# A change to a kernel

A Trainium2 kernel in raw Bass. Each change is traced through the code before it is run; then its result is given, and at the end why.

## The inputs

The reference program's inputs, by name, type and shape:

~~~text
x: float32 [3125, 256]
src: int32 [100000]
dst: int32 [100000]
edge_attr_3: float32 [100000, 3]
edge_attr_4: float32 [100000, 4]
edge_attr_8: float32 [100000, 8]
edge_weight: float32 [100000]
L0_gnn_W6: float32 [256, 256]
L0_gnn_b6: float32 [256]
L0_gnn_W7: float32 [256, 256]
L0_gnn_b7: float32 [256]
L0_gnn_Wp: float32 [256, 256]
L0_gnn_bp: float32 [256]
L1_gnn_w1_s: float32 [64, 64]
L1_gnn_w1_v: float32 [64, 64]
L1_gnn_wsc_s: float32 [64, 64]
L1_gnn_wsc_v: float32 [64, 64]
L1_gnn_w2_s: float32 [128, 64]
L1_gnn_w2_v: float32 [128, 64]
L1_gnn_fc_w1: float32 [8, 64]
L1_gnn_fc_w2: float32 [64, 64]
L1_gnn_fc_w3: float32 [64, 256]
L1_gnn_g_s: float32 [64]
L1_gnn_g_v: float32 [64]
L2_gnn_W: float32 [256, 256]
L2_gnn_a_src: float32 [8, 32]
L2_gnn_a_dst: float32 [8, 32]
L2_gnn_edge_W: float32 [256, 3]
L2_gnn_edge_b: float32 [256]
L2_gnn_bias: float32 [256]
L3_gnn_W: float32 [256, 256]
L3_gnn_b: float32 [256]
~~~

## The kernel

This version passes the check below. Parts that the changes do not touch are left out, as marked.

~~~python
from contextlib import ExitStack
import numpy as np
import concourse.bass as bass
from concourse import mybir
F32, I32, BF16 = mybir.dt.float32, mybir.dt.int32, mybir.dt.bfloat16
ALU, ACT, AX = mybir.AluOpType, mybir.ActivationFunctionType, mybir.AxisListType
def up(n, m):
    return -(-n // m) * m
P = 128
N, E, D = 3125, 100000, 256
NB = -(-N // P)
NPAD = NB * P
LAST = N - (NB - 1) * P
BJ = 16
EJ = up(-(-E // P), BJ)
EF = E - (P - 1) * EJ
PADS = EJ - EF
SUB = 32
NBD = NPAD // SUB
H, HD = 8, 32
MUL = 64
NCD = up((E + (P - 1) * -(-N // SUB)) // P, 16)
GS = 2
NUS = up((E + (GS * P - 1) * NB) // (GS * P), 16)
NCS = NUS * GS
RD, RS = 8, 16
D_IDX, D_DL, D_W, D_EA, D_ONE, D_DL32 = 0, 1, 2, 3, 6, 7
S_IDX, S_SL, S_SH, S_EA = 0, 1, 2, 6
TW = D + H
BIG = float(2.0 ** 100)
EPS0, EPS1 = 1e-12, 1e-5
class Signal:
    def __init__(self, sem):
        self.s, self.base = sem, 0
    def n(self, k):
        return self.base + k
    def over(self, k):
        self.base += k
class Slots:
    def __init__(self, sems):
        self.sems, self.base = sems, [0] * len(sems)
    def s(self, c, ring):
        return self.sems[c % ring]
    def n(self, c, ring):
        return self.base[c % ring] + 16 * (c // ring + 1)
    def over(self, items, ring):
        for c in range(items):
            self.base[c % ring] += 16
class Numbers:
    def __init__(self, eng, regs, row, top):
        self.eng, self.regs, self.row, self.top, self.first = eng, regs, row, top, None
    def at(self, i):
        if self.first != i // 16:
            self.first = i // 16
            self.eng.load(self.regs, self.row[0:1, self.first * 16:self.first * 16 + 16])
        return self.eng.snap(self.regs[i % 16], min_val=0, max_val=self.top)
def program(nc, t, out):
    with ExitStack() as ctx:
        v, a, pe, g, sp = nc.vector, nc.scalar, nc.tensor, nc.gpsimd, nc.sync
        known = {}
        def signal(name):
            if name not in known:
                known[name] = Signal(ctx.enter_context(nc.semaphore(name)))
            return known[name]
        def again(old, count):
            new = Signal(old.s)
            new.over(old.base + count)
            return new
        def slots(name, n):
            return Slots([ctx.enter_context(nc.semaphore(f"{name}{k}")) for k in range(n)])
        def dram(name, shape, dt=F32):
            return nc.dram_tensor(name, shape, dt, kind="Internal").ap()
        def sb(name, width, dt=F32, parts=P):
            return ctx.enter_context(nc.sbuf_tensor(name, [parts, width], dt))[:, :]
        ps = [ctx.enter_context(nc.psum_tensor(f"bank{i}", [P, 512], F32))[:, :] for i in range(8)]
        rec_d_dram, rec_s_dram = dram("rec_d", (P * NCD + PADS, RD)), dram("rec_s", (P * NCS + PADS, RS))
        key_dram = [dram(f"key_dram{k}", (EJ, P)) for k in range(2)]
        x_table, h6_table = dram("x_table", (NPAD, TW)), dram("h6_table", (NPAD, D))
# ... lines 79 to 84 left out
        JD, JS = up(NCD, P) // P, up(NUS, P) // P
# ... lines 86 to 104 left out
        def cut(buf, at, n, *dims):
            r = buf[:, at:at + n]
            if len(dims) == 2:
                r = r.rearrange("p (a b) -> p a b", a=dims[0])
            if len(dims) == 3:
                r = r.rearrange("p (a b c) -> p a b c", a=dims[0], b=dims[1])
            return r
        def lanes(col, n, k):
            return col.rearrange("p (n o) -> p n o", o=1).to_broadcast([col.shape[0], n, k])
        def rows(row, n, k):
            return row.rearrange("p (o k) -> p o k", o=1).to_broadcast([row.shape[0], n, k])
        def two(name):
            return t[name].rearrange("(k p) n -> p k n", p=P)
        def everywhere(name, n):
            return t[name].rearrange("(o n) -> o n", o=1).to_broadcast([P, n])
        def by_rank(table):
            rows_in = table.shape[0] - PADS
            return table[0:rows_in].rearrange("(p c) r -> p (c r)", p=P)
        v_step, a_step = signal("vector_step"), signal("scalar_step")
        def then_v(ins):
            ins.then_inc(v_step.s, 1)
            v_step.over(1)
            v.wait_ge(v_step.s, v_step.n(0))
        def then_a(ins):
            ins.then_inc(a_step.s, 1)
            a_step.over(1)
            a.wait_ge(a_step.s, a_step.n(0))
        met = signal("engines_met")
        def meet():
            for eng in (v, a, pe, g):
                eng.drain().then_inc(met.s, 1)
            for eng in (v, a, pe, g, sp):
                eng.wait_ge(met.s, met.n(4))
            met.over(4)
        def registers(eng, name):
            return [eng.alloc_register(f"{name}{i}") for i in range(16)]
        regs_v, regs_v2, regs_t = registers(v, "block_v"), registers(v, "block_v2_"), registers(pe, "block_t")
        made, number_made, consts = signal("pool_made"), signal("numbers_counted"), signal("constants")
        src_in, dst_in, w_in, prefilled = signal("src_in"), signal("dst_in"), signal("w_in"), signal("prefilled")
        attrs_in, attrs_staged = signal("attrs_in"), signal("attrs_staged")
        keys_ready, key_turned, key_kept, key_out = (signal("keys_ready"), signal("key_turned"), signal("key_kept"),
                                                     signal("key_out"))
        counted_hot, counted_used = signal("counted_hot"), signal("counted_used")
        totals, offsets_in, start_ready = signal("totals"), signal("offsets_in"), signal("start_ready")
        ranked_hot, prefix_done, prefix_kept = signal("ranked_hot"), signal("prefix_done"), signal("prefix_kept")
        lanes_turned, lanes_hot = signal("lanes_turned"), signal("lanes_hot")
        picks_done, bcast_used = signal("picks_done"), signal("bcast_used")
        rows_ready, fields_staged = signal("rows_ready"), signal("fields_staged")
        bcast_in = slots("bcast_in", 2)
        numbers_ready, numbers_out, numbers_in = signal("numbers_ready"), signal("numbers_out"), signal("numbers_in")
        scattered_s, scattered_d, deg_kept = signal("scattered_s"), signal("scattered_d"), signal("degrees_kept")
        src_i = idx_s[:, 0:EJ]
        at = [0]
        def take(width, dt=F32):
            r = big[:, at[0]:at[0] + width]
            at[0] += width
            assert at[0] <= big.shape[1]
            return r.bitcast(dt) if dt != F32 else r
        dst_i, w_raw = take(EJ, I32), take(EJ)
        key_f = [take(EJ) for _ in range(2)]
        key_lo = [take(EJ // 2, BF16) for _ in range(2)]
        key_hi = [take(EJ // 2, BF16) for _ in range(2)]
        LW, HW = BJ * P // 2, (BJ * NB + 1) // 2
        WW = (BJ * 3 * NB + 1) // 2
        hot_lo = [take(LW, BF16).rearrange("p (j k) -> p j k", j=BJ) for _ in range(2)]
        hot_hi = [take(HW, BF16)[:, 0:BJ * NB].rearrange("p (j k) -> p j k", j=BJ) for _ in range(2)]
        hot_w = [take(WW, BF16)[:, 0:BJ * 3 * NB].rearrange("p (j s k) -> p j s k", j=BJ, s=3) for _ in range(2)]
        cnt_lo = [take(LW, BF16).rearrange("p (j k) -> p j k", j=BJ) for _ in range(2)]
        cnt_hi = [take(HW, BF16)[:, 0:BJ * NB].rearrange("p (j k) -> p j k", j=BJ) for _ in range(2)]
        snap = [take((BJ + 1) * NB).rearrange("p (j k) -> p j k", j=BJ + 1) for _ in range(2)]
        row_of = [take(EJ, I32) for _ in range(2)]
        QUARTERS = 4
        EH = EJ // QUARTERS
# ... lines 178 to 180 left out
        w_part = rec_d[:, EH * 15:EH * 15 + 3 * EJ // 2].bitcast(BF16).rearrange("p (s j) -> p s j", s=3)
        stage_s = acc[:, 0:EJ * RS].rearrange("p (j r) -> p j r", r=RS)
        stage_d = x[:, 0:EJ * RD].rearrange("p (j r) -> p j r", r=RD)
        bcast = [cut(ring, k * BJ * P, BJ * P, BJ, P) for k in range(2)]
        o = 2 * BJ * P
# ... lines 186 to 199 left out
        HT = BJ // 2
        lane_hot = [cut(wts, k * HT * P, HT * P, HT, P) for k in range(2)]
        lower, left = wts[:, 2 * HT * P:2 * HT * P + P], wts[:, 0:EJ]
        ident_b = wts[:, 2 * HT * P + P:2 * HT * P + P + P // 2].bitcast(BF16)
        hot_bank = [ps[bank].bitcast(BF16) for bank in (1, 7)]
        ones, before, before32 = small[:, 0:P], small[:, P:2 * P], small[:, 2 * P:3 * P]
        iota_b = small[:, 3 * P:3 * P + P // 2].bitcast(BF16)
        o = 3 * P + P // 2
        nodes, start = small[:, o:o + NB], small[:, o + NB:o + 2 * NB]
        o += 2 * NB
        units, firsts = small[:, o:o + NBD], small[:, o + NBD:o + 2 * NBD]
        units_i = small[:, o + 2 * NBD:o + 3 * NBD].bitcast(I32)
        assert o + 3 * NBD <= small.shape[1]
        pad_s, pad_d = sl_s[:, 0:NCS], norm[:, 0:NCD]
        counted = ring[:, 0:JD * NBD]
        number_s, number_d = deg_d[:, 0:JS], deg_d[:, JS:JS + JD]
        bucket_of, bucket_i = ring[:, 1000:1000 + JD], ring[:, 1100:1100 + JD].bitcast(I32)
        bucket_i32, block_i = ring[:, 1200:1200 + JD].bitcast(I32), ring[:, 1300:1300 + JD].bitcast(I32)
        DIN = 9600
        NBATCH = EJ // BJ
        def prepare_pool():
            g.iota(iota, [[1, P]], base=0, channel_multiplier=0,
                   allow_small_or_imprecise_dtypes=True).then_inc(made.s, 1)
            g.iota(lane, [[0, 1]], base=0, channel_multiplier=1,
                   allow_small_or_imprecise_dtypes=True).then_inc(made.s, 1)
            g.memset(pad_s, 0.0).then_inc(made.s, 1)
            g.memset(pad_d, 0.0).then_inc(made.s, 1)
            g.wait_ge(made.s, 4)
            g.memset(pad_s.rearrange("p (c r) -> p c r", r=RS)[:, :, S_SL], -1.0).then_inc(made.s, 1)
            g.memset(pad_d.rearrange("p (c r) -> p c r", r=RD)[:, :, D_DL], -1.0).then_inc(made.s, 1)
            g.memset(pad_d.rearrange("p (c r) -> p c r", r=RD)[:, :, D_DL32], -1.0).then_inc(made.s, 1)
            g.iota(number_s, [[1, JS]], base=0, channel_multiplier=JS,
                   allow_small_or_imprecise_dtypes=True).then_inc(number_made.s, 1)
            g.iota(number_d, [[1, JD]], base=0, channel_multiplier=JD,
                   allow_small_or_imprecise_dtypes=True).then_inc(number_made.s, 1)
            g.wait_ge(prefilled.s, 32)
            g.wait_ge(attrs_staged.s, 4 * QUARTERS)
            g.wait_ge(fields_staged.s, 1)
            for k, (stage, table, landed) in enumerate(((stage_s, rec_s_dram, scattered_s),
                                                        (stage_d, rec_d_dram, scattered_d))):
                for j in range(EJ):
                    if j % BJ == 0:
                        g.wait_ge(rows_ready.s, k * NBATCH + j // BJ + 1)
                    g.indirect_dma_start(
                        out=table, out_offset=bass.IndirectOffsetOnAxis(ap=row_of[k][:, j:j + 1], axis=0),
                        in_=stage[:, j, :], in_offset=None).then_inc(landed.s, 16)
        def lane_rows(name, j0, nj):
            inner = 1 if len(t[name].shape) == 1 else t[name].shape[1]
            flat = t[name] if inner == 1 else t[name].rearrange("e k -> (e k)")
            whole = flat[0:127 * EJ * inner].rearrange("(p n) -> p n", p=127)[:, j0 * inner:(j0 + nj) * inner]
            last = flat[127 * EJ * inner:E * inner].rearrange("(p n) -> p n", p=1)
            parts = [(0, whole[0:112]), (112, whole[112:127])]
            if j0 < EF:
                parts.append((127, last[:, j0 * inner:min(j0 + nj, EF) * inner]))
            return parts
        def load_lanes(buf, name, j0, nj, landed):
            for p0, part in lane_rows(name, j0, nj):
                sp.dma_start(buf[p0:p0 + part.shape[0], 0:part.shape[1]], part).then_inc(landed.s, 16)
        def prepare_sync():
            sp.wait_ge(consts.s, 1)
            load_lanes(src_i, "src", 0, EJ, src_in)
            load_lanes(dst_i, "dst", 0, EJ, dst_in)
            load_lanes(w_raw, "edge_weight", 0, EJ, w_in)
            sp.wait_ge(made.s, 7)
            sp.dma_start(rec_d_dram[0:P * NCD].rearrange("(p n c) r -> p n (c r)", p=P, n=RD),
                         rows(pad_d, RD, NCD)).then_inc(prefilled.s, 16)
            sp.dma_start(rec_s_dram[0:P * NCS].rearrange("(p n c) r -> p n (c r)", p=P, n=RS),
                         rows(pad_s, RS, NCS)).then_inc(prefilled.s, 16)
            for part in range(QUARTERS):
# ... lines 269 to 289 left out
            kept = ((bucket_i[:, 0:JS], blk_s_dram, blk_s_row, P * JS), (bucket_i32, b32_dram, b32_row, P * JD),
                    (block_i, blk_d_dram, blk_d_row, P * JD))
            for n, (buf, table, row, length) in enumerate(kept):
                sp.wait_ge(numbers_ready.s, n + 1)
                sp.dma_start(table, buf).then_inc(numbers_out.s, 16)
                sp.wait_ge(numbers_out.s, 16 * (n + 1))
                sp.dma_start(row[0:1, 0:length], table.rearrange("(o p) j -> o (p j)", o=1)).then_inc(numbers_in.s, 16)
        def prepare_scalar():
            a.wait_ge(consts.s, 2)
            a.wait_ge(w_in.s, 48)
            landed = 0
            for part in range(QUARTERS):
                js = slice(part * EH, (part + 1) * EH)
                landed += 16 * 3 * (3 if part * EH < EF else 2)
                a.wait_ge(attrs_in.s, landed)
                a.copy(stage_s[:, js, S_SH:S_SH + 4], ea4_raw).then_inc(attrs_staged.s, 1)
                a.copy(stage_s[:, js, S_EA:S_EA + 8], ea8_raw).then_inc(attrs_staged.s, 1)
                a.copy(stage_d[:, js, D_EA:D_EA + 3], ea3_raw).then_inc(attrs_staged.s, 1)
                a.copy(stage_d[:, js, D_W], w_raw[:, js]).then_inc(attrs_staged.s, 1)
            for k in range(2):
                for b in range(NBATCH):
# ... lines 311 to 321 left out
        def count_tensor(k, b):
            at_b = k * NBATCH + b
            pe.wait_ge(counted_hot.s, at_b + 1)
            for q in range(BJ):
                ins = pe.matmul(ps[0][:, k * NB:(k + 1) * NB], cnt_lo[at_b % 2][:, q, :], cnt_hi[at_b % 2][:, q, :],
                                start=(b == 0 and q == 0), stop=(b == NBATCH - 1 and q == BJ - 1))
            ins.then_inc(counted_used.s, 1)
        def start_tensor(k):
            pe.wait_ge(totals.s, k + 1)
            pe.matmul(ps[0][:, 4 * NB:5 * NB], before32 if k else before, nodes, start=True, stop=True)
            if k == 0:
                pe.matmul(ps[0][:, 5 * NB:6 * NB], ones, nodes, start=True, stop=True).then_inc(offsets_in.s, 1)
            else:
                pe.matmul(ps[0][:, 5 * NB:9 * NB], ones, firsts[:, 0:4 * NB], start=True, stop=True
                          ).then_inc(offsets_in.s, 1)
            pe.wait_ge(start_ready.s, k + 1)
# ... lines 338 to 362 left out
        def pick_tensor(k, b):
            at_b = k * NBATCH + b
            pe.wait_ge(prefix_kept.s, at_b + 1)
            if at_b >= 2:
                pe.wait_ge(rows_ready.s, at_b - 1)
            for half in range(2):
                pe.wait_ge(lanes_hot.s, 2 * at_b + half + 1)
                for q in range(half * HT, (half + 1) * HT):
                    ins = pe.matmul(ps[4 + at_b % 2][:, q * NB:(q + 1) * NB], lane_hot[half][:, q - half * HT, :],
                                    snap[at_b % 2][:, q, :], start=True, stop=True)
                ins.then_inc(picks_done.s, 1)
# ... lines 374 to 393 left out
        def field(out_f, key, shift, mask):
            then_v(v.tensor_scalar(tmp_i, key, shift, mask, ALU.logical_shift_right, ALU.bitwise_and))
            then_v(v.tensor_copy(out_f, tmp_i))
        def count_vector(k, b):
            js, at_b = slice(b * BJ, (b + 1) * BJ), k * NBATCH + b
            if at_b >= 2:
                v.wait_ge(counted_used.s, at_b - 1)
            v.tensor_tensor(cnt_lo[at_b % 2], rows(iota_b, BJ, P), lanes(key_lo[k][:, js], BJ, P), ALU.is_equal)
            v.tensor_tensor(cnt_hi[at_b % 2], rows(iota_b[:, 0:NB], BJ, NB), lanes(key_hi[k][:, js], BJ, NB),
                            ALU.is_equal).then_inc(counted_hot.s, 1)
# ... lines 404 to 469 left out
        def degrees_vector(k, deg):
            then_v(v.tensor_reduce(deg[:, 0:NB], ps[6][:, k * P:k * P + 3 * NB].rearrange("p (s b) -> p b s", s=3),
                                   AX.X, ALU.add))
        def bucket_numbers(nb, j, number, ends, out_i):
            c3 = counted[:, 0:j * nb].rearrange("p (j b) -> p j b", j=j)
            then_v(v.tensor_tensor(c3, rows(ends, j, nb), lanes(number, j, nb), ALU.is_le))
            then_v(v.tensor_reduce(bucket_of[:, 0:j], c3, AX.X, ALU.add))
            return v.tensor_scalar(out_i[:, 0:j], bucket_of[:, 0:j], float(nb - 1), None, ALU.min)
        def prepare_vector():
# ... lines 479 to 481 left out
            v.drain().then_inc(consts.s, 1)
            v.memset(stage_s[:, :, 14:16], 0.0)
            v.memset(stage_d[:, :, D_ONE], 1.0)
            v.memset(ones, 1.0)
            then_v(v.memset(zeros, 0.0))
# ... lines 487 to 498 left out
            then_v(ins)
            for k, (key, landed) in enumerate(((src_i, src_in), (dst_i, dst_in))):
                v.wait_ge(landed.s, 48)
                v.tensor_copy(key_f[k], key).then_inc(keys_ready.s, 1)
                field(key_lo[k], key, 0, P - 1)
                field(key_hi[k], key, 7, (1 << 20) - 1)
            field(stage_s[:, :, S_SL], src_i, 0, P - 1)
            field(stage_d[:, :, D_DL], dst_i, 0, P - 1)
            field(stage_d[:, :, D_DL32], dst_i, 0, SUB - 1)
            v.tensor_copy(stage_s.bitcast(I32)[:, :, S_IDX], dst_i)
            v.tensor_copy(stage_d.bitcast(I32)[:, :, D_IDX], src_i)
            v.drain().then_inc(fields_staged.s, 1)
            for k in range(2):
# ... lines 512 to 548 left out
            degrees_vector(1, deg_d)
            v.drain().then_inc(deg_kept.s, 1)
        o = 0
        rec_b = cut(acc, o, 3 * P, 3, P)
# ... lines 553 to 559 left out
        RW = 16
        w_out = cut(acc, o, RW * D, RW, D)
        o += RW * D
        fc1 = cut(acc, o, 512, 4, P)
        o += 512
        fc2, fc3 = acc[:, o:o + P], acc[:, o + P:o + P + D]
        o += P + D
        assert o <= DIN
        fc_all = acc[:, o - 512 - P - D:o]
        din_t, din_row = ring[0:NB, 5200:5200 + P], acc[:, DIN:DIN + NPAD]
        fc_zeroed, fc_in, fc_scaled = signal("fc_zeroed"), signal("fc_in"), signal("fc_scaled")
        rec_b_in, w_stored = slots("rec_b_in", 3), slots("w_stored", 2)
        rec_turned, rec_kept = signal("rec_turned"), signal("rec_kept")
        first_done, first_act = signal("first_done"), signal("first_act")
        second_done, second_act = signal("second_done"), signal("second_act")
        third_done, w_kept = signal("third_done"), signal("w_kept")
        din_turned, din_ready = signal("din_turned"), signal("din_ready")
        din_out, din_in = signal("din_out"), signal("din_in")
        NG = NCS // 8
        def mlp_vector():
            v.wait_ge(scattered_s.s, 16 * EJ)
            v.memset(fc_all, 0.0).then_inc(fc_zeroed.s, 1)
            v.wait_ge(fc_in.s, 16 * 18)
            then_v(v.tensor_scalar(fc3, fc3, 0.125, None, ALU.mult))
            v.tensor_scalar(fc3[:, 2 * MUL:3 * MUL], fc3[:, 2 * MUL:3 * MUL], 0.5773502691896258, None,
                            ALU.mult).then_inc(fc_scaled.s, 1)
            v.wait_ge(din_turned.s, 1)
            v.tensor_copy(din_t, ps[4][0:NB, 0:P]).then_inc(din_ready.s, 1)
        def mlp_sync():
            sp.wait_ge(scattered_s.s, 16 * EJ)
            sp.wait_ge(fc_zeroed.s, 1)
            for k in range(8):
                sp.dma_start(fc1[k * RS + S_EA:k * RS + S_EA + 8, k // 2, (k % 2) * MUL:(k % 2) * MUL + MUL],
                             t["L1_gnn_fc_w1"]).then_inc(fc_in.s, 16)
            for k in range(2):
                sp.dma_start(fc2[k * MUL:(k + 1) * MUL, k * MUL:(k + 1) * MUL],
                             t["L1_gnn_fc_w2"]).then_inc(fc_in.s, 16)
                for to, part in enumerate((0, 2, 3, 1)):
                    sp.dma_start(fc3[k * MUL:(k + 1) * MUL, to * MUL:(to + 1) * MUL],
                                 t["L1_gnn_fc_w3"][:, part * MUL:(part + 1) * MUL]).then_inc(fc_in.s, 16)
            for n in range(NG + 2):
                if n < NG:
                    if n >= 3:
                        sp.wait_ge(rec_turned.s, n - 2)
                        sp.wait_ge(w_kept.s, 8 * (n - 2))
                    sp.dma_start(rec_b[:, n % 3, :], by_rank(rec_s_dram)[:, n * P:(n + 1) * P]
                                 ).then_inc(rec_b_in.s(n, 3), 16)
                i = n - 2
                if i >= 0:
                    sp.wait_ge(w_kept.s, 8 * (i + 1))
                    sp.dma_start(weights_dram[8 * i:8 * i + 8].rearrange("c p k -> p c k"),
                                 w_out[:, 8 * (i % 2):8 * (i % 2) + 8, :]).then_inc(w_stored.s(i, 2), 16)
            sp.wait_ge(din_ready.s, 1)
            sp.dma_start(din_dram, din_t).then_inc(din_out.s, 16)
            sp.wait_ge(din_out.s, 16)
            sp.dma_start(din_row, din_dram.rearrange("(o b) p -> o (b p)", o=1).to_broadcast([P, NPAD])
                         ).then_inc(din_in.s, 16)
        def mlp_tensor():
            pe.wait_ge(deg_kept.s, 1)
            pe.wait_ge(fc_scaled.s, 1)
            for n in range(8 * NG + 14):
# ... lines 621 to 646 left out
                if 0 <= c < NCS:
# ... lines 648 to 653 left out
                    pe.matmul(ps[5 + c % 3][:, 0:D], h2[half, i % 2, (k // 2) * P:(k // 2) * P + P],
                              fc3[half, :], start=True, stop=True).then_inc(third_done.s, 1)
            pe.wait_ge(deg_kept.s, 1)
            pe.wait_ge(second_act.s, NG)
            pe.transpose(ps[4][0:NB, 0:P], deg_d[:, 0:NB], ident).then_inc(din_turned.s, 1)
        def mlp_scalar():
            for n in range(8 * NG + 14):
                c = n - 5
                if c >= 0 and c % 8 == 0 and c // 8 < NG:
                    i = c // 8
                    a.wait_ge(rec_turned.s, i + 1)
                    if i >= 2:
                        a.wait_ge(first_done.s, i - 1)
                    a.copy(rec_t[:, i % 2, :], ps[0][:, 0:P]).then_inc(rec_kept.s, 1)
                c = n - 7
                if c >= 0 and c % 8 == 0 and c // 8 < NG:
                    i = c // 8
                    a.wait_ge(first_done.s, i + 1)
                    if i >= 2:
                        a.wait_ge(second_done.s, i - 1)
                    a.activation(h1[:, i % 2, :], ps[1], ACT.Silu, scale=float(1.0 / np.sqrt(8.0))
                                 ).then_inc(first_act.s, 1)
                c = n - 10
                if c >= 0 and c % 8 == 0 and c // 8 < NG:
                    i = c // 8
                    a.wait_ge(second_done.s, i + 1)
                    if i >= 2:
                        a.wait_ge(third_done.s, 8 * (i - 1))
                    a.activation(h2[:, i % 2, :], ps[4], ACT.Silu, scale=0.125).then_inc(second_act.s, 1)
                c = n - 14
                if 0 <= c < NCS:
                    i, k = c // 8, c % 8
                    a.wait_ge(third_done.s, c + 1)
                    if k == 0:
                        a.wait_ge(rec_b_in.s(i, 3), rec_b_in.n(i, 3))
                        if i >= 2:
                            a.wait_ge(w_stored.s(i, 2), w_stored.n(i, 2) - 16)
                    a.mul(w_out[:, c % RW, 0:2 * MUL], ps[5 + c % 3][:, 0:2 * MUL],
                          rec_b[:, i % 3, k * RS + S_SH:k * RS + S_SH + 1])
                    a.copy(w_out[:, c % RW, 2 * MUL:D], ps[5 + c % 3][:, 2 * MUL:D]).then_inc(w_kept.s, 1)
        prepare_pool()
        prepare_sync()
        prepare_scalar()
        prepare_tensor()
        prepare_vector()
        mlp_vector()
        mlp_sync()
        mlp_tensor()
        mlp_scalar()
        v.wait_ge(w_stored.s(NG - 2, 2), w_stored.n(NG - 2, 2))
        v.wait_ge(w_stored.s(NG - 1, 2), w_stored.n(NG - 1, 2))
        v.wait_ge(scattered_d.s, 16 * EJ)
        v.wait_ge(numbers_in.s, 48)
        meet()
        table_out, col_turned, col_kept = signal("table_out"), signal("col_turned"), signal("col_kept")
        col_product, col_ended = signal("col_product"), signal("col_ended")
        var_ready, root_ready = signal("var_ready"), signal("root_ready")
        table_ready, weights_in = signal("table_ready"), signal("weights_in")
        stats = ring[:, 5000:5000 + NB * 6].rearrange("p (b s) -> p b s", s=6)
        mv = ring[:, 5200:5200 + NB * 2].rearrange("p (b s) -> p b s", s=2)
        rstd = ring[:, 5300:5300 + NB]
        def root_scalar(buf):
            a.wait_ge(var_ready.s, var_ready.n(1))
            a.activation(buf, buf, ACT.Sqrt).then_inc(root_ready.s, 1)
            var_ready.over(1)
        def reciprocal_of_root(buf):
            v.wait_ge(root_ready.s, root_ready.n(1))
            root_ready.over(1)
            then_v(v.reciprocal(buf, buf))
        def layernorm_vector():
            for b in range(NB):
                ins = v.bn_stats(stats[:, b, :], x3[:, b, :])
            then_v(ins)
# ... lines 727 to 734 left out
            return ins
        def write_table(table, view):
            sp.wait_ge(table_ready.s, table_ready.n(1))
            sp.dma_start(table.rearrange("(b p) k -> p b k", p=P), view).then_inc(table_out.s, 16)
            table_ready.over(1)
            table_out.over(16)
        def load(buf, src):
            sp.dma_start(buf, src).then_inc(weights_in.s, 16)
            weights_in.over(16)
# ... lines 744 to 761 left out
        def linear_keep(b):
            a.wait_ge(col_turned.s, col_turned.n(b + 1))
            if b >= 4:
                a.wait_ge(col_product.s, col_product.n(b - 3))
            a.copy(turned[:, b % 4, :], ps[b % 4][:, 0:D]).then_inc(col_kept.s, 1)
        def linear_scalar():
            for b in range(NB):
                linear_keep(b)
        def linear_over():
            for s in (col_turned, col_kept, col_product, col_ended):
                s.over(NB)
        def relu_bias_vector(view, bias):
            for b in range(NB):
                v.wait_ge(col_product.s, col_product.n(b + 1))
                v.tensor_tensor(view[:, b, :], ps[4 + b % 4][:, 0:D], bias, ALU.add).then_inc(col_ended.s, 1)
                v.wait_ge(col_ended.s, col_ended.n(b + 1))
                ins = v.tensor_scalar(view[:, b, :], view[:, b, :], 0.0, None, ALU.max)
            return ins
        x_zeroed, x_in, rec_in = signal("x_zeroed"), signal("x_in"), signal("rec_in")
        hot_made, din_picked, normed = signal("hot_made"), signal("din_picked"), signal("normed")
        norm_squared, norm_rooted = signal("norm_squared"), signal("norm_rooted")
        weighed, summed, added = signal("weighed"), signal("summed"), signal("added")
        RG = 24
        gathered = slots("gathered", RG)
        w6, w7, wp = (cut(wts, k * 512, 512, 2, D) for k in range(3))
        b6, b7, bp = (wts[:, 1536 + k * D:1536 + (k + 1) * D] for k in range(3))
        staged = cut(big, 0, NB * TW, NB, TW)
        acc0 = cut(acc, 0, NB * D, NB, D)
        xg = cut(big, NB * TW, RG * TW, RG, TW)
        onehot = cut(ring, 0, 1024, 8, P)
        dst_hot = [cut(ring, 1024 * (1 + k), 1024, 8, P) for k in range(3)]
        picked = cut(ring, 4096, 8 * P, 8, P)
        din_e, root = small[:, 0:8], small[:, 16:32]
        def first_sync():
            load(w6, two("L0_gnn_W6"))
            load(w7, two("L0_gnn_W7"))
            load(wp, two("L0_gnn_Wp"))
            load(b6, everywhere("L0_gnn_b6", D))
            load(b7, everywhere("L0_gnn_b7", D))
            load(bp, everywhere("L0_gnn_bp", D))
            sp.dma_start(rec_d, by_rank(rec_d_dram)).then_inc(rec_in.s, 16)
            sp.wait_ge(x_zeroed.s, 1)
            sp.dma_start(x3[:, 0:NB - 1, :],
# ... lines 805 to 807 left out
        def first_pool():
            g.wait_ge(table_out.s, table_out.n(0))
            g.wait_ge(rec_in.s, 16)
            for c in range(NCD):
                if c >= RG:
                    g.wait_ge(summed.s, summed.n(c - RG + 1))
                g.indirect_dma_start(
                    out=xg[:, c % RG, :], out_offset=None, in_=x_table,
                    in_offset=bass.IndirectOffsetOnAxis(ap=recd3i[:, c, D_IDX:D_IDX + 1], axis=0)
                ).then_inc(gathered.s(c, RG), 16)
        def first_vector():
            v.memset(x, 0.0).then_inc(x_zeroed.s, 1)
# ... lines 820 to 827 left out
            for n in range(NCD + 16):
# ... lines 829 to 836 left out
                if 0 <= c < NCD:
# ... lines 838 to 844 left out
                    if c % 8 == 7:
# ... lines 846 to 848 left out
                        for k in range(8 * i, 8 * i + 8):
                            v.wait_ge(gathered.s(k, RG), gathered.n(k, RG))
                        r0, at8 = (8 * i) % RG, root[:, 8 * (i % 2):8 * (i % 2) + 8]
                        then_v(v.tensor_tensor(at8, xg[:, r0:r0 + 8, D], din_e, ALU.mult))
                        v.tensor_scalar(at8, at8, EPS0, None, ALU.add).then_inc(norm_squared.s, 1)
# ... lines 854 to 883 left out
        def first_tensor():
            for c in range(NCD):
                pe.wait_ge(gathered.s(c, RG), gathered.n(c, RG))
                pe.wait_ge(weighed.s, weighed.n(c + 1))
                if c >= 8:
                    pe.wait_ge(added.s, added.n(c - 7))
                pe.matmul(ps[c % 8][:, 0:D], onehot[:, c % 8, :], xg[:, c % RG, 0:D],
                          start=True, stop=True).then_inc(summed.s, 1)
        first_sync()
# ... lines 893 to 895 left out
        first_tensor()
        gathered.over(NCD, RG)
        weighed.over(NCD)
        summed.over(NCD)
# ... lines 900 to 902 left out
        def h6_vector():
            v.wait_ge(weights_in.s, weights_in.n(0))
            relu_bias_vector(h6, b6).then_inc(table_ready.s, 1)
# ... lines 906 to 914 left out
        hot4 = cut(ring, R2 * D, 512, 4, P)
        def gather_pool(slot, table, index, count, ring_len):
            g.wait_ge(table_out.s, table_out.n(0))
            for c in range(count):
                if c >= ring_len:
                    g.wait_ge(summed.s, summed.n(c - ring_len + 1))
                g.indirect_dma_start(
                    out=slot[:, c % ring_len, :], out_offset=None, in_=table,
                    in_offset=bass.IndirectOffsetOnAxis(ap=index(c), axis=0)).then_inc(gathered.s(c, ring_len), 16)
        def second_vector():
            then_v(v.memset(acc0, 0.0))
# ... lines 926 to 939 left out
        def second_tensor():
            for c in range(NCD):
                pe.wait_ge(gathered.s(c, R2), gathered.n(c, R2))
                pe.wait_ge(weighed.s, weighed.n(c + 1))
                if c >= 8:
                    pe.wait_ge(added.s, added.n(c - 7))
                pe.matmul(ps[c % 8][:, 0:D], hot4[:, c % 4, :], hg[:, c % R2, :],
                          start=True, stop=True).then_inc(summed.s, 1)
        gather_pool(hg, h6_table, lambda c: recd3i[:, c, D_IDX:D_IDX + 1], NCD, R2)
        second_vector()
        second_tensor()
        gathered.over(NCD, R2)
        weighed.over(NCD)
        summed.over(NCD)
# ... lines 954 to 961 left out
        def residual_vector():
            for b in range(NB):
                v.wait_ge(col_product.s, col_product.n(b + 1))
                v.tensor_tensor(x3[:, b, :], x3[:, b, :], ps[4 + b % 4][:, 0:D], ALU.add).then_inc(col_ended.s, 1)
                v.wait_ge(col_ended.s, col_ended.n(b + 1))
                ins = v.tensor_tensor(x3[:, b, :], x3[:, b, :], bp, ALU.add)
            then_v(ins)
# ... lines 969 to 984 left out
        def vector_parts(bank, b):
            for q in range(4):
                part = x3[:, b, 0:MUL] if q == 0 else x3[:, b, MUL + q - 1:4 * MUL:3]
                ins = pe.transpose(bank[0:MUL, q * P:(q + 1) * P], part, ident)
            return ins
        def parts_product(bank, at0, cols, weights):
            for q in range(4):
                w = weights[:, 0:MUL] if q == 0 else weights[:, MUL:2 * MUL]
                ins = pe.matmul(bank[:, at0 + q * MUL:at0 + (q + 1) * MUL], cols[0:MUL, q * P:(q + 1) * P], w,
                                start=True, stop=True)
            return ins
        def y_sync():
            sp.dma_start(big[:, 0:NCS * RS], by_rank(rec_s_dram)).then_inc(rec_in.s, 16)
            load(w1[:, 0:MUL], t["L1_gnn_w1_s"])
            load(w1[:, MUL:2 * MUL], t["L1_gnn_w1_v"])
            load(wsc[:, 0:MUL], t["L1_gnn_wsc_s"])
            load(wsc[:, MUL:2 * MUL], t["L1_gnn_wsc_v"])
            load(w2[:, 0:MUL], t["L1_gnn_w2_s"])
            load(w2[:, MUL:2 * MUL], t["L1_gnn_w2_v"])
            load(gain_s, everywhere("L1_gnn_g_s", MUL))
            load(gain_v, everywhere("L1_gnn_g_v", MUL))
            write_table(y_table, acc1[:, :, 0:D])
# ... lines 1007 to 1019 left out
        def y_scalar():
            for b in range(NB):
                a.wait_ge(col_turned.s, col_turned.n(b + 1))
                if b >= 2:
                    a.wait_ge(col_product.s, col_product.n(b - 1))
                a.copy(turned1[0:MUL, b % 2, :], ps[b % 2][0:MUL, :]).then_inc(col_kept.s, 1)
        def y_vector():
            v.wait_ge(rec_in.s, 32)
            v.tensor_copy(idx_s, recs3.bitcast(I32)[:, :, S_IDX])
            then_v(v.tensor_copy(sl_s, recs3[:, :, S_SL]))
            v.tensor_scalar(neg_sl, sl_s, -1.0, None, ALU.mult).then_inc(keys_kept.s, 1)
            for b in range(NB):
                v.wait_ge(col_product.s, col_product.n(b + 1))
                ins = v.tensor_scalar(acc1[:, b, 0:D], ps[2 + b % 2][:, 0:D], 0.125, None, ALU.mult)
                ins.then_inc(col_ended.s, 1)
            v.wait_ge(col_ended.s, col_ended.n(NB))
            v.drain().then_inc(table_ready.s, 1)
            v.wait_ge(weights_in.s, weights_in.n(0))
# ... lines 1038 to 1044 left out
        RY = 7
# ... lines 1046 to 1054 left out
        assert o <= ring.shape[1]
        w_rows_in = slots("w_rows_in", W1)
        oh1 = [cut(wts, 1408 + 512 * k, 512, 4, P) for k in range(2)]
        scaled_y, reduced, dotted = signal("scaled_y"), signal("reduced"), signal("dotted")
        mixed, mids_v, mids_g = signal("mixed"), signal("mids_v"), signal("mids_g")
        def third_sync():
            for c in range(NCS):
                if c >= W1:
                    sp.wait_ge(mixed.s, c - W1 + 1)
                sp.dma_start(w_rows[:, c % W1, :], weights_dram[c]).then_inc(w_rows_in.s(c, W1), 16)
        def vector_part(eng, c):
            m = mid[:, c % 2, :]
            vec = m[:, 0:3 * P].rearrange("p (d s u) -> p d s u", d=3, s=2)
            return eng.tensor_tensor(vec[:, :, 0, :], rows(m[:, 512:576], 3, MUL),
                                     lanes(recs3[:, c, S_SH + 1:S_SH + 4], 3, MUL), ALU.mult)
        def third_pool():
            for n in range(NCS + 6):
                if n < NCS:
                    if n >= RY:
                        g.wait_ge(mixed.s, n - RY + 1)
                    g.indirect_dma_start(
                        out=yg[:, n % RY, MUL:], out_offset=None, in_=y_table,
                        in_offset=bass.IndirectOffsetOnAxis(ap=idx_s[:, n:n + 1], axis=0)
                    ).then_inc(gathered.s(n, RY), 16)
                c = n - 6
                if c >= 0 and c % 2:
# ... lines 1081 to 1084 left out
        def third_scalar():
            a.wait_ge(keys_kept.s, 1)
            for n in range(NCS + 7):
                c = n - 7
                if c >= 0:
                    y = yg[:, c % RY, MUL:]
                    a.wait_ge(gathered.s(c, RY), gathered.n(c, RY))
                    if c >= 2:
                        a.wait_ge(reduced.s, c - 1)
# ... lines 1094 to 1261 left out
        def attention_tensor():
            pe.wait_ge(weights_in.s, weights_in.n(0))
            for ki in range(2):
                for ko in range(2):
                    ins = pe.transpose(ps[4 + ki][:, ko * P:(ko + 1) * P], w_att[:, ko, ki * P:(ki + 1) * P], ident)
            ins.then_inc(att_turned.s, 1)
            pe.wait_ge(att_kept.s, 1)
            linear_tensor(x3, w_att_t)
        def attention_scalar():
            for n in range(NB + 3):
                if n < NB:
                    linear_keep(n)
                b = n - 3
                if b >= 0:
                    a.wait_ge(col_product.s, col_product.n(b + 1))
                    if b >= 1:
                        a.wait_ge(col_ended.s, col_ended.n(b))
                    a.copy(hsrc[:, b, 0:D], ps[4 + b % 4][:, 0:D])
                    a.copy(hdst[:, b, 0:D], ps[4 + b % 4][:, 0:D]).then_inc(heads_kept.s, 1)
# ... lines 1281 to 1325 left out
        RB = 16
# ... lines 1327 to 1334 left out
        def logits_sync():
            for c in range(NCD):
                sp.wait_ge(gathered.s(c, R3), gathered.n(c, R3))
                sp.dma_start(rows_spill[c], ag[:, c % R3, 0:D]).then_inc(spill.s(c, R3), 16)
        def masked_part(eng, c):
            k = c % 4
            return eng.tensor_tensor(spread[:, k, :].rearrange("p (h n) -> p h n", h=H), rows(miss[:, k, :], H, SUB),
                                     lanes(alpha[:, c, :], H, SUB), ALU.add)
        def logits_pool():
            for n in range(NCD + 11):
                if n < NCD:
# ... lines 1346 to 1348 left out
                    g.indirect_dma_start(
                        out=ag[:, n % R3, :], out_offset=None, in_=att_table,
                        in_offset=bass.IndirectOffsetOnAxis(ap=recd3i[:, n, D_IDX:D_IDX + 1], axis=0)
                    ).then_inc(gathered.s(n, R3), 16)
                c = n - 11
                if c >= 0 and c % 4 == 3:
# ... lines 1355 to 1360 left out
        def one_hots_scalar(i, hot):
            for k in range(4):
                ins = a.activation(hot[:, k, :], iota, ACT.Abs, bias=neg_dl[:, 4 * i + k:4 * i + k + 1])
            then_a(ins)
            a.activation(hot, hot, ACT.Relu, bias=1.0, scale=-1.0).then_inc(hot_made.s, 1)
        def keep_turned_hots(i):
            a.copy(oh2_t[:, 4 * (i % 2):4 * (i % 2) + 4, :].rearrange("p k e -> p (k e)"),
                   ps[0]).then_inc(turned_kept.s, 1)
# ... lines 1369 to 1395 left out
        def turn_hots(i, hot):
            for k in range(4):
                ins = pe.transpose(ps[0][:, k * P:(k + 1) * P], hot[:, k, :], ident)
            ins.then_inc(hot_turned.s, 1)
# ... lines 1400 to 1440 left out
        def logits_vector():
            blk = Numbers(v, regs_v, b32_row, NBD - 1)
            for n in range(NCD + 21):
                c = n - 9
                if 0 <= c < NCD:
                    hd = ps[1 + c % 3]
                    v.wait_ge(heads_done.s, heads_done.n(c + 1))
                    v.wait_ge(enc_kept.s, c + 1)
                    v.wait_ge(gathered.s(c, R3), gathered.n(c, R3))
                    if c >= 2:
                        v.wait_ge(reduced_heads.s, c - 1)
# ... lines 1452 to 1528 left out
        def sums_sync():
            for c in range(NCD):
                if c >= RB:
                    sent = msgs_g if c % 2 else msgs_v
                    sp.wait_ge(sent.s, sent.n((c - RB) // 2 + 1))
                sp.dma_start(hs[:, c % RB, :], rows_spill[c]).then_inc(spill.s(c, RB), 16)
        def weighted_rows(eng, c):
            eng.wait_ge(exps.s, exps.n(c // 4 + 1))
            eng.wait_ge(spill.s(c, RB), spill.n(c, RB))
            if c >= 8:
                eng.wait_ge(summed.s, summed.n(c - 7))
            return eng.tensor_tensor(msg[:, c % 8, 0:D].rearrange("p (h d) -> p h d", h=H),
                                     hs[:, c % RB, :].rearrange("p (h d) -> p h d", h=H),
                                     lanes(msg[:, c % 8, D:TW], H, HD), ALU.mult)
        def sums_pool():
            for c in range(1, NCD, 2):
                weighted_rows(g, c).then_inc(msgs_g.s, 1)
# ... lines 1546 to 1635 left out
        def attention_end_vector():
            then_v(v.tensor_scalar(den, hsrc[:, :, D:TW], 1e-10, None, ALU.max))
            then_v(v.reciprocal(den, den))
            for b in range(NB):
                o2 = hsrc[:, b, 0:D]
                v.tensor_tensor(o2.rearrange("p (h d) -> p h d", h=H), o2.rearrange("p (h d) -> p h d", h=H),
                                lanes(den[:, b, :], H, HD), ALU.mult)
                then_v(v.tensor_tensor(x3[:, b, :], x3[:, b, :], bias, ALU.add))
                ins = v.tensor_tensor(x3[:, b, :], x3[:, b, :], o2, ALU.add)
            then_v(ins)
            layernorm_vector()
# ... lines 1647 to 1656 left out
        def scaled_vector():
            v.tensor_scalar(dinv, deg_d[:, NB:2 * NB], 1.0, None, ALU.add).then_inc(var_ready.s, 1)
            reciprocal_of_root(dinv)
            v.wait_ge(weights_in.s, weights_in.n(0))
            for b in range(NB):
                v.wait_ge(col_product.s, col_product.n(b + 1))
                v.tensor_tensor(scaled[:, b, :], ps[4 + b % 4][:, 0:D], b3, ALU.add).then_inc(col_ended.s, 1)
                v.wait_ge(col_ended.s, col_ended.n(b + 1))
                ins = v.tensor_scalar(scaled[:, b, :], scaled[:, b, :], dinv[:, b:b + 1], None, ALU.mult)
            ins.then_inc(table_ready.s, 1)
            then_v(v.memset(acc0, 0.0))
# ... lines 1668 to 1683 left out
        def fourth_tensor():
            for c in range(NCS):
                u = c // GS
                pe.wait_ge(hot_made.s, hot_made.n(c + 1))
                pe.wait_ge(gathered.s(c, R4), gathered.n(c, R4))
                if c % GS == 0 and u >= 4:
                    pe.wait_ge(added.s, added.n(u - 3))
                pe.matmul(ps[4 + u % 4][:, 0:D], oh4[:, c % 4, :], sg[:, c % R4, :],
                          start=(c % GS == 0), stop=(c % GS == GS - 1)).then_inc(summed.s, 1)
        def end_vector():
            v.wait_ge(added.s, added.n(NUS))
            for b in range(NB):
                then_v(v.tensor_tensor(acc0[:, b, :], acc0[:, b, :], scaled[:, b, :], ALU.add))
                ins = v.scalar_tensor_tensor(out=x3[:, b, :], in0=acc0[:, b, :], scalar=dinv[:, b:b + 1],
                                             in1=x3[:, b, :], op0=ALU.mult, op1=ALU.add)
            then_v(ins)
            layernorm_vector()
            v.drain().then_inc(table_ready.s, 1)
        def end_sync():
            sp.wait_ge(table_ready.s, table_ready.n(1))
            sp.dma_start(out[0:(NB - 1) * P, :].rearrange("(b p) k -> p b k", p=P),
                         x3[:, 0:NB - 1, :]).then_inc(stored.s, 16)
            sp.dma_start(out[(NB - 1) * P:N, :], x3[0:LAST, NB - 1, :]).then_inc(stored.s, 16)
            sp.wait_ge(stored.s, 32)
# ... lines 1708 to 1725 left out
        for eng in (v, a, pe, g):
            eng.wait_ge(stored.s, 32)
class Marks(dict):
    pass
_INS = ['x', 'src', 'dst', 'edge_attr_3', 'edge_attr_4', 'edge_attr_8', 'edge_weight', 'L0_gnn_W6', 'L0_gnn_b6',
# ... lines 1731 to 1734 left out
def kernel(**inputs):
# ... lines 1736 to 1739 left out
    for name in _INS:
        arr = np.ascontiguousarray(inputs[name])
        arrays[f"in_{name}"] = arr
        tensors[name] = nc.dram_tensor(f"in_{name}", arr.shape, mybir.dt.from_np(arr.dtype), kind="ExternalInput").ap()
    result = nc.dram_tensor("result", (N, D), F32, kind="ExternalOutput").ap()
# ... lines 1745 to 1748 left out
~~~

## The check

Each version is built for the chip and then run in the instruction-level simulator with its race detector on. The run must end, and the outputs must be finite and agree with the reference within bounds. A version can fail by a data race, a semaphore race, a deadlock, NaN or inf, wrong values, a read of memory that it has not written, or a refusal by the build. The simulator fills memory that was never written with NaN and refuses most reads of bytes that still belong to an earlier tile.

## Change 1, to the kernel above

~~~diff
--- before.py
+++ after.py
@@ -152,7 +152,15 @@
         rows_ready, fields_staged = signal("rows_ready"), signal("fields_staged")
         bcast_in = slots("bcast_in", 2)
         numbers_ready, numbers_out, numbers_in = signal("numbers_ready"), signal("numbers_out"), signal("numbers_in")
-        scattered_s, scattered_d, deg_kept = signal("scattered_s"), signal("scattered_d"), signal("degrees_kept")
+        deg_kept = signal("degrees_kept")
+        AHEAD = 4
+        RG = 24
+        gathered = slots("gathered", RG)
+        scattered = gathered
+        def wait_scattered(eng, orders):
+            last = orders * EJ - 1
+            for n in range(last - AHEAD + 1, last + 1):
+                eng.wait_ge(scattered.s(n, AHEAD), scattered.n(n, AHEAD))
         src_i = idx_s[:, 0:EJ]
         at = [0]
         def take(width, dt=F32):
@@ -235,14 +243,16 @@
             g.wait_ge(prefilled.s, 32)
             g.wait_ge(attrs_staged.s, 4 * QUARTERS)
             g.wait_ge(fields_staged.s, 1)
-            for k, (stage, table, landed) in enumerate(((stage_s, rec_s_dram, scattered_s),
-                                                        (stage_d, rec_d_dram, scattered_d))):
+            for k, (stage, table) in enumerate(((stage_s, rec_s_dram), (stage_d, rec_d_dram))):
                 for j in range(EJ):
                     if j % BJ == 0:
                         g.wait_ge(rows_ready.s, k * NBATCH + j // BJ + 1)
+                    n = k * EJ + j
+                    if n >= AHEAD:
+                        g.wait_ge(scattered.s(n, AHEAD), scattered.n(n - AHEAD, AHEAD))
                     g.indirect_dma_start(
                         out=table, out_offset=bass.IndirectOffsetOnAxis(ap=row_of[k][:, j:j + 1], axis=0),
-                        in_=stage[:, j, :], in_offset=None).then_inc(landed.s, 16)
+                        in_=stage[:, j, :], in_offset=None).then_inc(scattered.s(n, AHEAD), 16)
         def lane_rows(name, j0, nj):
             inner = 1 if len(t[name].shape) == 1 else t[name].shape[1]
             flat = t[name] if inner == 1 else t[name].rearrange("e k -> (e k)")
@@ -577,7 +587,7 @@
         din_out, din_in = signal("din_out"), signal("din_in")
         NG = NCS // 8
         def mlp_vector():
-            v.wait_ge(scattered_s.s, 16 * EJ)
+            wait_scattered(v, 1)
             v.memset(fc_all, 0.0).then_inc(fc_zeroed.s, 1)
             v.wait_ge(fc_in.s, 16 * 18)
             then_v(v.tensor_scalar(fc3, fc3, 0.125, None, ALU.mult))
@@ -586,7 +596,7 @@
             v.wait_ge(din_turned.s, 1)
             v.tensor_copy(din_t, ps[4][0:NB, 0:P]).then_inc(din_ready.s, 1)
         def mlp_sync():
-            sp.wait_ge(scattered_s.s, 16 * EJ)
+            wait_scattered(sp, 1)
             sp.wait_ge(fc_zeroed.s, 1)
             for k in range(8):
                 sp.dma_start(fc1[k * RS + S_EA:k * RS + S_EA + 8, k // 2, (k % 2) * MUL:(k % 2) * MUL + MUL],
@@ -702,9 +712,10 @@
         mlp_scalar()
         v.wait_ge(w_stored.s(NG - 2, 2), w_stored.n(NG - 2, 2))
         v.wait_ge(w_stored.s(NG - 1, 2), w_stored.n(NG - 1, 2))
-        v.wait_ge(scattered_d.s, 16 * EJ)
+        wait_scattered(v, 2)
         v.wait_ge(numbers_in.s, 48)
         meet()
+        scattered.over(2 * EJ, AHEAD)
         table_out, col_turned, col_kept = signal("table_out"), signal("col_turned"), signal("col_kept")
         col_product, col_ended = signal("col_product"), signal("col_ended")
         var_ready, root_ready = signal("var_ready"), signal("root_ready")
@@ -781,8 +792,6 @@
         hot_made, din_picked, normed = signal("hot_made"), signal("din_picked"), signal("normed")
         norm_squared, norm_rooted = signal("norm_squared"), signal("norm_rooted")
         weighed, summed, added = signal("weighed"), signal("summed"), signal("added")
-        RG = 24
-        gathered = slots("gathered", RG)
         w6, w7, wp = (cut(wts, k * 512, 512, 2, D) for k in range(3))
         b6, b7, bp = (wts[:, 1536 + k * D:1536 + (k + 1) * D] for k in range(3))
         staged = cut(big, 0, NB * TW, NB, TW)
~~~

### Trace

1. The hunks in order.
 - Hunk 1: `scattered_s` and `scattered_d` go. `RG = 24` and `gathered = slots("gathered", RG)` move up, `scattered = gathered` is an alias, and `AHEAD = 4` and `wait_scattered` are new.
 - Hunk 2: in `prepare_pool` the scatters count on slot `n % 4`, and a wait is added before each issue from n = 4.
 - Hunk 3: `mlp_vector` waits on four slots in place of one total.
 - Hunk 4: `mlp_sync` does the same.
 - Hunk 5: the closing vector wait uses two orders, and `scattered.over(2 * EJ, AHEAD)` follows `meet()`.
 - Hunk 6: the old definitions of `RG` and `gathered` go.

2. Numbers. ceil(100000 / 128) = 782, so EJ = 784. EF = 100000 - 127 * 784 = 432, and NBATCH = 49. The scatters number n = 0..783 for `rec_s_dram` and 784..1567 for `rec_d_dram`. 784 and 1568 are both multiples of 4, so every slot gets exactly 196 scatters per order and 392 in all.

3. Names. `RG` and `gathered` are now bound before `prepare_pool` and before their later readers (`xg`, `first_pool`, `first_tensor`), which sit in the same function scope. The printed lines rebind neither in between. `AHEAD` and `scattered` are bound before the closures that use them are called. The printed text has no other use of `scattered_s` or `scattered_d` beyond those replaced. The left-out lines, such as those of `prepare_vector` and `mlp_tensor`, cannot be searched. Two semaphores fewer are allocated and the 24 are only allocated earlier, so the hardware semaphores are not strained further.

4. The Pool loop, first trips. n = 0..3 issue with no slot wait, on slots 0..3, each adding 16. At n = 4, `scattered.s(4, 4)` is slot 0 and `scattered.n(0, 4)` = 0 + 16 * (0 + 1) = 16, which only n = 0 can supply. At n = 7 slot 3 must reach 16 from n = 3. A middle trip: n = 402 is slot 2, needing n(398, 4) = 16 * (99 + 1) = 1600, and slot 2 has by then been ordered by n = 2, 6, ..., 398, which is 100 scatters. At n = 784 slot 0 needs n(780, 4) = 16 * 196 = 3136, supplied by n = 780. The last, n = 1567, needs slot 3 at n(1563, 4) = 16 * 391 = 6256. Every threshold equals the slot's ordered total, so no off-by-one stops the loop.

5. Can a partial count fool a wait? The Trainium skill's DMA page warns that two DMAs in flight on one semaphore can fill a count early. Here n waits for n - 4 in full before it is issued, so one slot never has two scatters in flight. Only the full 16 of the awaited scatter meets each wait. That is the one-semaphore-per-in-flight-slot form which that page asks for.

6. `wait_scattered(eng, 1)`: last = 783, n = 780..783, slots 0..3, each at 16 * (195 + 1) = 3136. Does this cover scatters 0..779? Scatter n - 4 finished before scatter n was issued, so the chain on each slot carries back to the first. All four slots together give all 784. With orders = 2, n = 1564..1567 and each threshold is 16 * 392 = 6272, the full total.

7. Could the second order's increments meet the wait for 3136 in place of the first's? n = 784 reaches slot 0 only after `g` itself has seen 3136 there, and the same holds for 785, 786 and 787 on their slots. A late vector or sync wait may see 3152 or more, but then 3136 was already reached by the proper scatters. The counts are never cleared between, so the wait stays true.

8. Is there a cycle through the new Pool waits? `g` now blocks on its own earlier scatters. Each needs the `prefilled`, `attrs_staged`, `fields_staged` and `rows_ready` counts awaited before it, and no later Pool instruction. `rows_ready` is incremented in lines left out; the printed waits of the prepare phase name no scatter count. In the printed calls `prepare_vector()` comes before `mlp_vector()`, so the vector's wait at 3136 stands behind all of `prepare_vector`, which by its place holds the row work of both orders. `mlp_sync` waits after `prepare_sync`, likewise. Nothing printed on another engine waits, ahead of the work that the scatters need, for a later Pool instruction that this loop would hold back.

9. Buffers freed by these waits. `stage_s` is acc[:, 0:12544], and `fc_all` lies below DIN = 9600 in it, so `v.memset(fc_all, 0.0)` overwrites scatter sources. The four waits precede it, so the reads by scatters 0..783 are done. `rec_b` also lies in acc and reads `rec_s_dram`; `sp` passes the same four waits first, so both the overwrite and the table read are ordered. `w_out` is written by `a` after `third_done`, behind PE's wait on `fc_scaled`, which is behind the vector wait. `stage_d` is in x, first cleared by `v.memset(x, 0.0)` after `wait_scattered(v, 2)`. The DMA read of `rec_d_dram` in `first_sync` follows `meet()`, where `sp` waits for the vector's drain.

10. Base carry-over. `scattered.over(2 * EJ, AHEAD)` runs 1568 steps and adds 392 * 16 = 6272 to base[0..3], leaving base[4..23] at 0. The object is the same as `gathered`. In `first_pool`, c = 0 increments slot 0 and its readers wait for n(0, 24) = 6272 + 16 = 6288; c = 4 waits for 0 + 16 = 16; c = 24 on slot 0 gives 6272 + 32 = 6304. These are evaluated when the code is emitted, after `over`, so the bases agree.

11. Could a gather increment come while a scatter wait is still open? The vector waits for 6272 on all four slots and only then drains into `met`; `g` has passed its own scatter waits before its drain. `sp` does not increment `met`, but its scatter waits stand before the w_out stores, and the vector waits for `w_stored` of NG - 2 and NG - 1 before `meet()`. So the first gather is behind every old wait. NCS = 832 and NG = 104, so both those stores exist.

12. Later rings. `first_tensor` and `second_tensor` use `gathered.n(...)`, and `gathered.over(NCD, RG)` and `gathered.over(NCD, R2)` are printed; each use of `gathered` that is printed goes through `n`, so the offset of 6272 is carried. Other `over` calls are left out. The slot reaches 6272 before gathers, about half of the old 16 * 784 = 12544. The first gather adds 37 * 16 = 592 to a slot. The ring lengths R2, R3 and R4 are not printed, so the final total is not formed here.

13. Issuer and legality. The slots are incremented by Pool DMAs in both phases, in steps of 16. The scatter's own operands, `row_of[k][:, j:j + 1]` and `stage[:, j, :]`, are unaltered. No SBUF or PSUM bytes are added.

14. Weighing. No fault was followed to a failure. The riskiest new access is the reuse of slots 0..3 by the gathers with a nonzero base. It is closed by `wait_scattered(v, 2)` ahead of `meet()` together with `scattered.over(2 * EJ, AHEAD)`. The remaining risk is in unseen lines. The forecast is that the version passes.

Verdict before the run: it passes the check (chance of passing: 90 in 100).

### Result

The version passed the check. It also gave the right result on a Trainium2 chip.

## Why change 1 passed

A near version failed with a semaphore race:

~~~text
SemaphoreRace: Pool (I-77) waits for semaphore $135 scattered_s >= 16, which can be met by Pool (I-65) (incremented it to 16) and also by Pool (I-74) (incremented it to 64): on hardware the wait may pass after either.
~~~

From that version to this one (the hunks that bear on the fault; 4 others are left out):

~~~diff
--- before.py
+++ after.py
@@ -153,5 +153,13 @@
         bcast_in = slots("bcast_in", 2)
         numbers_ready, numbers_out, numbers_in = signal("numbers_ready"), signal("numbers_out"), signal("numbers_in")
-        scattered_s, scattered_d, deg_kept = signal("scattered_s"), signal("scattered_d"), signal("degrees_kept")
+        deg_kept = signal("degrees_kept")
+        AHEAD = 4
+        RG = 24
+        gathered = slots("gathered", RG)
+        scattered = gathered
+        def wait_scattered(eng, orders):
+            last = orders * EJ - 1
+            for n in range(last - AHEAD + 1, last + 1):
+                eng.wait_ge(scattered.s(n, AHEAD), scattered.n(n, AHEAD))
         src_i = idx_s[:, 0:EJ]
         at = [0]
@@ -237,14 +244,14 @@
             g.wait_ge(attrs_staged.s, 4 * QUARTERS)
             g.wait_ge(fields_staged.s, 1)
-            for k, (stage, table, landed) in enumerate(((stage_s, rec_s_dram, scattered_s),
-                                                        (stage_d, rec_d_dram, scattered_d))):
+            for k, (stage, table) in enumerate(((stage_s, rec_s_dram), (stage_d, rec_d_dram))):
                 for j in range(EJ):
                     if j % BJ == 0:
                         g.wait_ge(rows_ready.s, k * NBATCH + j // BJ + 1)
-                    if j >= AHEAD:
-                        g.wait_ge(landed.s, 16 * (j - AHEAD + 1))
+                    n = k * EJ + j
+                    if n >= AHEAD:
+                        g.wait_ge(scattered.s(n, AHEAD), scattered.n(n - AHEAD, AHEAD))
                     g.indirect_dma_start(
                         out=table, out_offset=bass.IndirectOffsetOnAxis(ap=row_of[k][:, j:j + 1], axis=0),
-                        in_=stage[:, j, :], in_offset=None).then_inc(landed.s, 16)
+                        in_=stage[:, j, :], in_offset=None).then_inc(scattered.s(n, AHEAD), 16)
         def lane_rows(name, j0, nj):
             inner = 1 if len(t[name].shape) == 1 else t[name].shape[1]
@@ -706,7 +713,8 @@
         v.wait_ge(w_stored.s(NG - 2, 2), w_stored.n(NG - 2, 2))
         v.wait_ge(w_stored.s(NG - 1, 2), w_stored.n(NG - 1, 2))
-        v.wait_ge(scattered_d.s, 16 * EJ)
+        wait_scattered(v, 2)
         v.wait_ge(numbers_in.s, 48)
         meet()
+        scattered.over(2 * EJ, AHEAD)
         table_out, col_turned, col_kept = signal("table_out"), signal("col_turned"), signal("col_kept")
         col_product, col_ended = signal("col_product"), signal("col_ended")
~~~

The place to break is the throttle wait in `prepare_pool`: up to four scatters are in flight, and each finishes in its own time. It holds because `scattered.s(n, AHEAD)` gives each in-flight scatter its own semaphore. Scatter n waits for `scattered.n(n - AHEAD, AHEAD)` on the slot it will increment, so only scatter n - 4 can complete that value: n = 4 needs 16 on slot 0, n = 1567 needs 6256 on slot 3.

The near version kept one semaphore for each table and `g.wait_ge(landed.s, 16 * (j - AHEAD + 1))`. Its message says that I-77's wait for 16 can be met by I-65 or by I-74, whose increment brings the count to 64. The value 64 is four scatters of 16: likely I-65 is the first and I-74 the fourth, all in flight before the first throttle wait.

The message faults a wait for a partial count that either of two in-flight scatters can meet, and for such waits the DMA page of the Trainium skill advises one semaphore per in-flight slot, not one per stream.

Reuse by the gathers holds because `wait_scattered(v, 2)` sees 6272 on all four slots before `meet()`, and `scattered.over(2 * EJ, AHEAD)` starts the gathers' thresholds on those four slots above that. The original kernel waited on its scatter semaphores only for the total, `16 * EJ`, in the printed lines.

The trace in hindsight. The forecast was right. Step 5 decided it: one scatter per slot in flight, so each wait has one source. Recounted: EJ 784, 196 scatters per slot and order, thresholds 3136, 6256 and 6272, NCS 832, NG 104, 37 gathers on slot 0.

Steps 3, 8 and 12 rested on left-out lines: unseen uses of the removed names, the place of the `rows_ready` increments, and the later ring lengths and `over` calls. The pass settles these for the checker, and the right result on a chip agrees with it for that run. Steps 7, 10 and 11 closed the carry from scatters to gathers, which the run supports.

To carry over. When a change bounds the DMAs in flight by waiting on partial counts, check that each increment that a wait did not count is ordered after that wait or after the increments that it counted. Where the semaphores are used again, check that each new increment is ordered after every old wait, or after the increments that the wait counted, and that the bases advance by exactly what was added.
